# A change to a kernel

A Trainium2 kernel in raw Bass. Each change is traced through the code before it is run; then its result is given, and at the end why.

## The inputs

From the reference program:

~~~python
kernel_name = 'mk_decoder_preln_d1_seqx_r2_e878f8'
~~~

The reference program's inputs, by name, type and shape:

~~~text
x: float32 [16, 224, 512]
ctx_768: float32 [16, 750, 384]
mask_BxS2_bf1: bool [16, 750]
L0_attn_W_in: float32 [3072, 512]
L0_attn_b_in: float32 [3072]
L0_attn_W_out: float32 [512, 1024]
L0_attn_b_out: float32 [512]
L0_xattn_Wq: float32 [512, 512]
L0_xattn_Wk: float32 [384, 512]
L0_xattn_Wv: float32 [384, 512]
L0_xattn_Wo: float32 [512, 512]
L0_ffn_router_w: float32 [8, 512]
L0_ffn_wg: float32 [8, 512, 2048]
L0_ffn_wu: float32 [8, 512, 2048]
L0_ffn_wd: float32 [8, 2048, 512]
~~~

## The kernel

This version passes the check below. Parts that the changes do not touch are left out, as marked.

~~~python
import concourse.bass as bass
from concourse import mybir
from contextlib import ExitStack
import numpy as np
F32 = mybir.dt.float32
F32R = mybir.dt.float32r
I32 = mybir.dt.int32
U32 = mybir.dt.uint32
ALU = mybir.AluOpType
ACT = mybir.ActivationFunctionType
AX = mybir.AxisListType
B, T, D = 16, 224, 512
N = B * T
P = 128
HT = T // 2
KD = D // P
EPS = 1e-5
SH, SD = 16, 64
SG = SH // 4
SV = SH * SD
# ... lines 21 to 26 left out
def hold(e, gate, sem, value):
    e.wait_ge(sem, value)
    if not isinstance(value, int):
        e.sem_inc(gate, 1)
PAIRS = SH // 2
SLN_STEPS = 2 + 2 + 3 + 9 + 2
class Opening:
    def __init__(self, c, nc):
# ... lines 35 to 54 left out
        self.pt = {2 + i: place(f"x_pt{2 + i}", at + i * block, [KR, 3, 2 * T]) for i in range(2)}
# ... lines 56 to 60 left out
        self.pt[0] = place("x_pt0", 2 * W, [KR, 3, 2 * T])
        self.part = place("part", 2 * W + block, [KR, 2 * T])
        self.rz = place("x_rz", 2 * W + block + 2 * T, [P, T])
        self.ident = c.enter_context(nc.sbuf_tensor("ident", [P, P], F32))
        def sem(name):
            return c.enter_context(nc.semaphore(name))
# ... lines 67 to 71 left out
def self_attention(nc, x, ctx, cmask, w_in, b_in, w_out, b_out, w_q, w_k, w_v, router_w, cst, x1, x1n, obias, op):
    with ExitStack() as outer:
        def sb(stack, name, shape, dt=F32):
            return stack.enter_context(nc.sbuf_tensor(name, shape, dt))
        def sem(name):
            return outer.enter_context(nc.semaphore(name))
# ... lines 78 to 85 left out
        gate, const_loaded, x_loaded, ln = (sem(n) for n in ("gate", "const_loaded", "x_loaded", "ln"))
# ... lines 87 to 233 left out
        with ExitStack() as c:
# ... lines 235 to 244 left out
            pt = [sb(c, f"pt{i}", [HT, 2, 3 * HT]) for i in range(2)]
            yT_hi, yT_lo = (sb(c, n, [P, PAIRS, T], F32R) for n in ("yT_hi", "yT_lo"))
            pj = c.enter_context(nc.psum_tensor("pj", [P, 512], F32))
# ... lines 248 to 250 left out
            psY = c.enter_context(nc.psum_tensor("psY", [P, 512], F32))
# ... lines 252 to 261 left out
            def below(n, k):
                return isinstance(n, int) and n < k
# ... lines 264 to 270 left out
            with nc.Block() as block:
# ... lines 272 to 330 left out
                def _(pe):
                    def turn_x(b, h, o):
                        pe.wait_ge(ln, SLN_STEPS * b + SLN_STEPS)
                        for k in range(KD):
                            m = pe.transpose(o[:, k * HT:(k + 1) * HT], xt[:, h, k * P:(k + 1) * P], ident[0:HT, 0:HT])
                        m.then_inc(x_turned, 1)
# ... lines 337 to 343 left out
                    def project_v(part, h, o):
                        rows, cols = slice(h * HT, (h + 1) * HT), slice(2 * SV + part * 512, 2 * SV + part * 512 + 512)
                        for k in range(KD):
                            m = mm3(pe, o[0:HT, :], (xT_hi[:, k, rows], xT_lo[:, k, rows]),
                                    (win_hi[:, k, cols], win_lo[:, k, cols]), k == 0, k == KD - 1)
                        m.then_inc(v_full, 1)
                    def project_out(part, h, o):
                        rows = slice(h * HT, (h + 1) * HT)
                        for k in range(4 * part, 4 * part + 4):
                            m = mm3(pe, o[0:HT, :], (yT_hi[:, k, rows], yT_lo[:, k, rows]), (wout_hi[:, k, :], wout_lo[:, k, :]),
                                    k == 0, k == PAIRS - 1)
                        if part:
                            m.then_inc(o_full, 1)
                    def scores(t, par):
# ... lines 358 to 361 left out
                        for h in range(2):
                            n, q, to = HT * (h + 1), slice(h * HT, h * HT + HT), h * HT
                            for a, b_ in ((hi, hi), (hi, lo), (lo, hi)):
                                for hd in range(2):
                                    rows = slice(hd * SD, hd * SD + SD)
# ... lines 367 to 378 left out
                    def values(t, u, par):
                        pe.wait_ge(pt_ready, 2 * t + 2)
                        if not below(t, 1):
                            pe.wait_ge(y_ready, t)
                        for r in range(2):
                            for hd in range(2):
                                cols = (2 * u + hd) * SD
                                m = pe.matmul(psY[hd * SD:hd * SD + SD, r * HT:T], v[:, r, cols:cols + SD],
                                              pt[par][:, hd, r * T:T + r * HT], start=(r == 0), stop=(r == 1))
                        m.then_inc(y_full, 1)
# ... lines 389 to 459 left out
                def _(act):
# ... lines 461 to 471 left out
                    def out_v(n, part, h):
                        act.wait_ge(v_full, n + 1)
                        act.activation(v[:, h, part * 512:part * 512 + 512], pv[h][0:HT, :], ACT.Copy).then_inc(v_out, 1)
                    def exps(t, par):
                        for hd in range(2):
                            act.wait_ge(s_taken, 2 * t + hd + 1)
                            act.activation(pr[par][:, hd, 0:HT], pr[par][:, hd, 0:HT], ACT.Exp, bias=mx[par][:, hd, 0:1], scale=-1.0,
                                           accum_out=sums[par][:, hd, 0:1])
                            act.activation(pr[par][:, hd, HT:3 * HT], pr[par][:, hd, HT:3 * HT], ACT.Exp, bias=mx[par][:, hd, 1:2],
                                           scale=-1.0, accum_out=sums[par][:, hd, 1:2]).then_inc(p_ready, 1)
# ... lines 482 to 515 left out
                    def high_w(i):
                        act.wait_ge(op.w_loaded[i], 16)
                        act.activation((op.wq, op.wk, op.wv)[i][0][:], op.raws[i][:], ACT.Copy).then_inc(op.w_hi, 1)
# ... lines 519 to 524 left out
                def _(pool):
# ... lines 526 to 531 left out
                    def add_bias(b):
                        pool.wait_ge(xres_loaded, 16 * b + 16)
                        pool.tensor_tensor(xres[:], xres[:], obias[:].unsqueeze(1).to_broadcast((HT, 2, D)), ALU.add).then_inc(xres_ready, 1)
# ... lines 535 to 549 left out
                def _(dve):
# ... lines 551 to 562 left out
                    def rotate(t, u):
                        i, par = u % 4, u % 2
                        dve.wait_ge(turned, t + 1)
                        dve.tensor_tensor(qk[i][:], qk[i][:], qks[i][:], ALU.add).then_inc(rope, 1)
# ... lines 567 to 594 left out
                    def residual(b, h):
                        dve.wait_ge(xres_ready, b + 1)
                        dve.wait_ge(o_full, 2 * b + h + 1)
                        dve.tensor_tensor(xres[:, h, :], pv[h][0:HT, :], xres[:, h, :], ALU.add).then_inc(o_ready, 1)
# ... lines 599 to 650 left out
KB = 6
KR = S2 // KB
CD = C // P
XH, XD = 16, 32
HALF = S2 // 2
# ... lines 656 to 665 stand in the diff
U_LAST = [n for n in UNITS if n[0] not in "XC" and n not in ("Q0", "Q1", "K00", "K01", "V00", "V01", "V02", "V03")]
U_LAST = U_LAST + "M1_4 N0_14 N1_14 L_14 N0_15 N1_15 L_15".split()
BANKS = 3
class Bank:
    def __init__(self, at, b, per_batch):
        self.bank = at % BANKS
        self.n = at + b * per_batch
        self.before = at // BANKS + b * (per_batch // BANKS)
        self.after = self.before + 1
# ... lines 675 to 699 left out
def cross_attention(nc, x1, x1n, ctx, cmask, w_o, router_w, cst, x2, rows_w, logits, op):
    with ExitStack() as outer:
        def sb(stack, name, shape, dt=F32):
            return stack.enter_context(nc.sbuf_tensor(name, shape, dt))
        def sem(name):
            return outer.enter_context(nc.semaphore(name))
        wq, wk, wv, wo, ident, rw = op.wq, op.wk, op.wv, op.wo, op.ident, op.rw
        rwT = sb(outer, "rwT", [P, KD, E])
        with ExitStack() as c:
# ... lines 709 to 715 stand in the diff
            ones = sb(c, "x_ones", [KR, XD])
            valid = sb(c, "valid", [P, 1])
# ... lines 718 to 726 stand in the diff
            pj = [c.enter_context(nc.psum_tensor(f"x_pj{i}", [P, 512], F32)) for i in range(BANKS)]
            psS = c.enter_context(nc.psum_tensor("x_psS", [P, 2, 512], F32))
            psE = [c.enter_context(nc.psum_tensor(f"x_psE{i}", [P, 512], F32)) for i in range(2)]
            psYZ = c.enter_context(nc.psum_tensor("x_psYZ", [P, 512], F32))
            psY, psZ = psYZ[:, 0:T], psYZ[:, T:2 * T]
# ... lines 732 to 734 left out
            pj_full, hi_done, s_full, s_taken, m_split, valid_done = (
                sem("x_" + n) for n in ("pj_full", "hi_done", "s_full", "s_taken", "m_split", "valid_done"))
            st_full, exp_done, y_full, z_full, recip, y_ready, mask_step, parted, pt_summed = (
                sem("x_" + n) for n in ("st_full", "exp_done", "y_full", "z_full", "recip", "y_ready", "mask_step", "parted", "pt_summed"))
            rln, xr_ready, xr_stored = (sem("x_" + n) for n in ("rln", "xr_ready", "xr_stored"))
            newton = sem("x_newton")
            last_sum, last_out, last_added = (sem("x_" + n) for n in ("last_sum", "last_out", "last_added"))
# ... lines 742 to 744 left out
            q_placed = [sem(f"q_placed{j}") for j in range(2)]
# ... lines 746 to 752 left out
            def below(n, k):
                return isinstance(n, int) and n < k
            def k_mult(g):
                return 16 * (4 if g < 2 else 3)
            def max_placed(t, i):
                return 32 * t + 16 * i + 16
# ... lines 759 to 764 stand in the diff
                with e.Fori(2, B - 1) as b:
                    body(b, False, False)
                body(B - 1, False, True)
            with nc.Block() as block:
                @block.sync
                def _(sp):
# ... lines 771 to 795 left out
                    def place_k(t, b, g, units, heads=range(4)):
# ... lines 797 to 803 left out
                        for j in heads:
# ... lines 805 to 809 left out
                            rows = slice(32 * j, 32 * j + 32)
                            sp.dma_start(slot[0:32, :].bitcast(F32), src[0][rows, :].bitcast(F32)).then_inc(k_placed[j], 16)
                            sp.dma_start(slot[32:64, :].bitcast(F32), src[1][rows, :].bitcast(F32)).then_inc(k_placed[j], 16)
                            sp.dma_start(slot[64:96, :].bitcast(F32), src[0][rows, :].bitcast(F32)).then_inc(k_placed[j], 16)
                            if g < 2:
                                sp.dma_start(slot[96:97, :].bitcast(F32), mk[96:97, :]).then_inc(k_placed[j], 16)
                    def place_q(b, half, units, heads=range(4)):
                        if 0 in heads:
                            for u in units:
                                hold(sp, gate, pj_free[u.bank], u.after)
                            if not below(b, 1):
                                hold(sp, gate, st_full, 48 * b - 24 + 24 * half)
                        for j in heads:
# ... lines 823 to 829 stand in the diff
                    sp.wait_ge(op.n_stored, 16 * B)
                    place_q(0, 0, [unit_of(-1, "Q0"), unit_of(-1, "Q1")])
                    place_k(0, 0, 0, [unit_of(-1, "K00"), unit_of(-1, "K01")])
# ... lines 833 to 892 left out
                def _(pool):
                    for n, f in enumerate(fills):
                        pool.memset(f, 1.0).then_inc(filled, 1)
# ... lines 896 to 908 stand in the diff
                    def root(b, i):
                        k = NEWTON_STEPS * b
# ... lines 911 to 917 left out
                        pool.tensor_scalar(a, a, -0.5, 1.5, ALU.mult, ALU.add).then_inc(newton, 1)
# ... lines 919 to 935 left out
                def _(pe):
# ... lines 937 to 940 left out
                    def done(u):
                        pe.wait_ge(pj_free[u.bank], u.after)
                    def turn_x(u, b, h):
                        pe.wait_ge(x_loaded, 16 * b + 16)
                        o = bank(u)
                        for k in range(KD):
                            m = pe.transpose(o[:, k * HT:(k + 1) * HT], xt[:, h, k * P:(k + 1) * P], ident[0:HT, 0:HT])
                        m.then_inc(pj_full, 1)
                    def turn_ctx(u, b, k, s):
                        pe.wait_ge(c_loaded, 16 * b + 16)
                        o = bank(u)
                        for i in range(3):
                            m = pe.transpose(o[:, i * KR:(i + 1) * KR], ctxt[:, 3 * s + i, k * P:(k + 1) * P], ident[0:KR, 0:KR])
                        m.then_inc(pj_full, 1)
                    def project_q(u, i, *x_units):
                        for x in x_units:
                            done(x)
                        o, cols = bank(u), slice(i * P, (i + 1) * P)
                        for k in range(KD):
                            m = mm3(pe, o[:, 0:T], (wq[0][:, k, cols], wq[1][:, k, cols]), (xT[0][:, k, :], xT[1][:, k, :]),
                                    k == 0, k == KD - 1)
                        m.then_inc(pj_full, 1)
                    def project_k(u, g, s, *c_units):
                        for x in c_units:
                            done(x)
                        o, cols, rows = bank(u), slice(g * P, (g + 1) * P), KHALF[s]
# ... lines 967 to 970 left out
                    def project_v(u, half, r):
                        o, rows, cols = bank(u), slice(r * KR, (r + 1) * KR), slice(half * 256, half * 256 + 256)
                        for k in range(CD):
                            m = mm3(pe, o[0:KR, 0:256], (cT[0][:, k, rows], cT[1][:, k, rows]), (wv[0][:, k, cols], wv[1][:, k, cols]),
                                    k == 0, k == CD - 1)
                        m.then_inc(pj_full, 1)
                    def project_out(u, b, h):
                        pe.wait_ge(y_ready, 4 * b + 4)
                        o = bank(u)
                        for k in range(KD):
                            m = pe.matmul(o[0:HT, :], yT[:, k, h * HT:(h + 1) * HT], wo[:, k, :], start=(k == 0), stop=(k == KD - 1))
                        m.then_inc(pj_full, 1)
# ... lines 983 to 1020 left out
                    def values(t, g):
                        pe.wait_ge(exp_done, 12 * t + 12)
                        if not below(t, 1):
                            pe.wait_ge(y_ready, t)
                        for r in range(KB):
# ... lines 1026 to 1032 stand in the diff
                            pe.wait_ge(pt_summed, 4 * t + 3)
                            pe.wait_ge(last_sum, 1)
# ... lines 1035 to 1041 stand in the diff
                        m = pe.transpose(psYZ[:, k * E:(k + 1) * E], rw[:, k * P:(k + 1) * P], ident[0:E, 0:E])
                    m.then_inc(rw_turned, 1)
                    for h in range(2):
                        turn_x(unit_of(-1, f"X{h}"), 0, h)
                    for s in range(2):
                        for k in range(CD):
                            turn_ctx(unit_of(-1, f"C{k}{s}"), 0, k, s)
# ... lines 1049 to 1057 left out
                    def body(b, first, last):
                        t = 4 * b
                        old = not below(b, 2)
                        def U(name):
                            return unit_of(b, name)
                        def first_gap(g, j):
# ... lines 1064 to 1066 left out
                            elif j == 2:
# ... lines 1068 to 1071 left out
                                elif g == 2 and not last:
                                    turn_ctx(U("C00"), b + 1, 0, 0)
                                    turn_ctx(U("C10"), b + 1, 1, 0)
                                elif g == 3 and not last:
                                    project_v(U("V02"), 0, 2)
                            elif j == 3:
                                if g == 0 and not last:
                                    turn_x(U("X0"), b + 1, 0)
                                elif g == 1 and old:
                                    turn_rows(U("N1"), b - 2, 1)
                                elif g == 2 and not last:
                                    turn_ctx(U("C01"), b + 1, 0, 1)
# ... lines 1084 to 1110 stand in the diff
                                if g == 0:
                                    project_q(U("Q3"), 3)
                                elif g == 1:
                                    project_v(U("V13"), 1, 3)
                                    if old:
                                        turn_rows(U("N0"), b - 2, 0)
                                elif g == 2 and not last:
                                    project_q(U("Q0"), 0, U("X0"))
                                    turn_ctx(U("C20"), b + 1, 2, 0)
# ... lines 1120 to 1135 stand in the diff
                                pe.wait_ge(q_placed[g // 2], 192 * b + 192)
                            for j in range(4):
# ... lines 1138 to 1141 left out
                                if prev:
                                    if j in (0, 2):
                                        pe.wait_ge(m_placed, max_placed(n - 1, j // 2))
                                    shifted(n - 1, gp, j, (0, 1))
                                first_gap(g, j)
                                if prev:
                                    shifted(n - 1, gp, j, (2,))
                                scores(n, g, j, 1)
# ... lines 1150 to 1159 stand in the diff
                        if k == KD - 1:
                            m.then_inc(last_out, 1)
                    n, last = 4 * B, lambda name: unit_of(B - 1, name)
# ... lines 1163 to 1168 stand in the diff
                    turn_rows(last("N1_14"), B - 2, 1)
                    pe.wait_ge(m_placed, max_placed(n - 1, 1))
# ... lines 1171 to 1188 left out
                def _(act):
# ... lines 1190 to 1192 left out
                    def high_x(u, h):
                        o = full(u)
                        act.activation(xT[0][:, :, h * HT:(h + 1) * HT], o[:, 0:4 * HT].rearrange("p (k t) -> p k t", k=KD),
                                       ACT.Copy).then_inc(hi_done, 1)
                    def high_ctx(u, k, s):
                        o = full(u)
                        act.activation(cT[0][:, k, s * HALF:(s + 1) * HALF], o[:, 0:HALF], ACT.Copy).then_inc(hi_done, 1)
# ... lines 1200 to 1209 stand in the diff
                                act.wait_ge(k_placed[j], placed(b, g - 2) if g > 1 else placed(b - 1, g + 2))
                        o, cols = full(u), KHALF[s]
                        act.activation(kT[g % 2][0][:, cols], o[:, 0:cols.stop - cols.start], ACT.Copy).then_inc(hi_done, 1)
                    def out_v(u, half, r):
                        o = full(u)
                        act.activation(v[:, r, half * 256:half * 256 + 256], o[0:KR, 0:256], ACT.Copy).then_inc(pj_free[u.bank], 1)
                    def out_max(u, t, i):
# ... lines 1217 to 1219 left out
                        act.activation(m_row[:], o[0:8, 0:HT], ACT.Copy).then_inc(pj_free[u.bank], 1)
                    def mask(b, i):
                        if i == 0:
# ... lines 1223 to 1226 left out
                            act.activation(mk[:], mk8[:], ACT.Copy).then_inc(mask_step, 1)
                        elif i == 1:
                            act.wait_ge(valid_done, b + 1)
                            act.wait_ge(mask_step, 3 * b + 1)
                            act.activation(mk[96:97, :], mk[96:97, :], ACT.Copy, scale=BIG, bias=-BIG).then_inc(mask_step, 1)
                        else:
                            act.wait_ge(mask_step, 3 * b + 2)
                            act.activation(mk[96:97, :], mk[96:97, :], ACT.Copy, scale=valid[96:97, :]).then_inc(mask_step, 1)
                    def normalise(b, halves=range(2)):
# ... lines 1236 to 1241 left out
                        for h in halves:
                            act.activation(xr[:, h, :], xres[:, h, :], ACT.Identity, bias=lnw[:, 6 + h:7 + h],
                                           scale=lnw[:, 2 + h:3 + h]).then_inc(xr_ready, 1)
                    def out_rows(u, h):
                        o = full(u)
                        act.activation(xrT[h][:], o[:, 0:4 * HT].rearrange("p (k t) -> p k t", k=KD), ACT.Copy).then_inc(pj_free[u.bank], 1)
                    def out_logits(u, b):
# ... lines 1249 to 1261 stand in the diff
                    act.wait_ge(rw_turned, 1)
                    act.activation(rwT[:], psYZ[:, 0:KD * E].rearrange("p (k e) -> p k e", k=KD), ACT.Copy).then_inc(rw_out, 1)
                    for h in range(2):
                        high_x(unit_of(-1, f"X{h}"), h)
# ... lines 1266 to 1276 left out
                    def body(b, first, last):
                        t = 4 * b
                        old = not below(b, 2)
                        def U(name):
                            return unit_of(b, name)
                        def first_gap(g, j):
# ... lines 1283 to 1285 left out
                            elif j == 2:
# ... lines 1287 to 1290 left out
                                elif g == 2 and not last:
                                    high_ctx(U("C00"), 0, 0)
                                    high_ctx(U("C10"), 1, 0)
                                elif g == 3 and not last:
                                    out_v(U("V02"), 0, 2)
                            elif j == 3:
                                if g == 0 and not last:
                                    high_x(U("X0"), 0)
                                elif g == 1 and old:
                                    out_rows(U("N1"), 1)
                                elif g == 2 and not last:
# ... lines 1302 to 1314 stand in the diff
                                if g == 0:
                                    high_q(U("Q2"), b, 2)
                                elif g == 1:
# ... lines 1318 to 1327 stand in the diff
                                    high_q(U("Q3"), b, 3)
                                elif g == 1:
                                    out_v(U("V13"), 1, 3)
                                    if old:
                                        out_rows(U("N0"), 0)
                                elif g == 2 and not last:
                                    high_q(U("Q0"), b + 1, 0)
                                    high_ctx(U("C20"), 2, 0)
                                elif g == 3 and not last:
                                    out_v(U("V03"), 0, 3)
                                out_max(U(f"M0_{g}"), t + g, 0)
                            else:
# ... lines 1340 to 1345 stand in the diff
                                    if not last:
                                        mask(b + 1, 1)
# ... lines 1348 to 1370 stand in the diff
                    normalise(B - 1, [0])
                    out_rows(unit_of(B - 1, "N0_15"), 0)
                    out_logits(unit_of(B - 1, "L_15"), B - 1)
                @block.vector
                def _(dve):
                    def any_key(b):
                        dve.wait_ge(mask_step, 3 * b + 1)
                        dve.tensor_reduce(valid[:], mk[:], AX.X, ALU.max).then_inc(valid_done, 1)
                    def hi_ready(b, name):
                        dve.wait_ge(hi_done, split_no(b, name) + 1)
# ... lines 1381 to 1386 left out
                    def low_ctx(b, k, s):
# ... lines 1388 to 1390 left out
                        dve.tensor_tensor(cT[1][:, k, cols], pj[u.bank][:, 0:HALF], cT[0][:, k, cols].bitcast(F32),
                                          ALU.subtract).then_inc(pj_free[u.bank], 1)
# ... lines 1393 to 1399 stand in the diff
                        hi_ready(b, f"K{g}{s}")
                        dve.tensor_tensor(kT[g % 2][1][:, cols], pj[u.bank][:, 0:cols.stop - cols.start],
                                          kT[g % 2][0][:, cols].bitcast(F32), ALU.subtract).then_inc(pj_free[u.bank], 1)
                    def maximum(t, j, h):
                        dve.wait_ge(s_full, 8 * t + 2 * j + h + 1)
                        dve.tensor_reduce(mx[:, j, h:h + 1], psS[0:HT, :, 0:376], AX.XY, ALU.max).then_inc(s_taken, 1)
# ... lines 1406 to 1412 left out
                    def invert(t, i):
                        dve.wait_ge(z_full, t + 1)
                        cols = slice(i * HT, i * HT + HT)
                        dve.reciprocal(rz[:, cols], psZ[:, cols]).then_inc(recip, 1)
# ... lines 1417 to 1421 left out
                    def residual(u, b, h):
                        dve.wait_ge(xres_loaded, 16 * b + 16)
                        dve.wait_ge(pj_full, u.n + 1)
                        dve.tensor_tensor(xres[:, h, :], pj[u.bank][0:HT, :], xres[:, h, :], ALU.add).then_inc(pj_free[u.bank], 1)
                    def router_norm(b, part, units=None):
# ... lines 1427 to 1435 left out
                        elif part == 1:
# ... lines 1437 to 1440 left out
                            dve.tensor_scalar(w, mv[:, :, 1], EPS, None, ALU.add).then_inc(rln, 1)
                        elif part == 2:
# ... lines 1443 to 1445 left out
                            dve.tensor_scalar(y.bitcast(I32), y.bitcast(I32), -1.0, float(0x5F3759DF), ALU.mult, ALU.add).then_inc(rln, 1)
# ... lines 1447 to 1456 left out
                    def body(b, first, last):
                        t = 4 * b
                        old = not below(b, 2)
                        def U(name):
                            return unit_of(b, name)
                        def first_gap(g, j):
                            n, pprev = t + g, not (first and g < 2)
                            if j == 0:
                                if g == 1 and not last:
                                    low_x(b, 1)
                                elif g == 2 and not first:
                                    residual(U("O0"), b - 1, 0)
# ... lines 1469 to 1474 stand in the diff
                                if pprev:
                                    out_y(n - 2, (g + 2) % 4, U("O1") if g == 2 and not first else None)
                                if g == 2 and not last:
                                    low_ctx(b, 2, 0)
                        def second_gap(g, j):
                            n, pprev = t + g, not (first and g < 2)
                            nxt, ng = not (last and g == 3), (g + 1) % 4
                            if j == 0:
                                if nxt:
                                    low_k(b, ng, 0)
                                if g == 3 and not last:
                                    low_ctx(b, 2, 1)
# ... lines 1487 to 1494 stand in the diff
                                split_max(n, 0)
                                if g == 0:
                                    low_q(b, 2)
# ... lines 1498 to 1500 left out
                                elif g == 3 and not first:
                                    router_norm(b - 1, 1)
                                if pprev:
                                    invert(n - 2, 1)
                                if g == 2 and not last:
                                    low_q(b, 0)
                            else:
                                split_max(n, 1)
                                if g == 0 and not last:
                                    low_x(b, 0)
                                elif g == 1 and not last:
                                    any_key(b + 1)
                                elif g == 2 and not last:
                                    low_ctx(b, 0, 1)
                                    low_q(b, 1)
# ... lines 1516 to 1525 left out
                    def root(n):
                        a, y, w, shift = (lnw[:, 2 * i:2 * i + 2] for i in range(4))
                        for i in range(3):
# ... lines 1529 to 1533 left out
                            dve.scalar_tensor_tensor(y, a, 1.5, y, ALU.add, ALU.mult).then_inc(rln, 1)
# ... lines 1535 to 1537 left out
                    def normalise(b, halves, count):
                        dve.wait_ge(xr_stored, 16 * b)
                        for h in halves:
                            dve.tensor_scalar(xr[:, h, :], xres[:, h, :], lnw[:, 2 + h:3 + h], lnw[:, 6 + h:7 + h], ALU.mult,
                                              ALU.add).then_inc(count, 1)
                    n = 4 * B
                    root(RLN_STEPS * (B - 1))
                    normalise(B - 2, range(2), xr_ready)
                    for i in range(2):
# ... lines 1547 to 1553 stand in the diff
                    dve.wait_ge(xres_loaded, 16 * B)
                    for h in range(2):
                        dve.wait_ge(last_out, h + 1)
                        dve.tensor_tensor(xres[:, h, :], psS[0:HT, h, :], xres[:, h, :], ALU.add).then_inc(last_added, 1)
                    router_norm(B - 1, 0)
                    for part in range(1, 3):
# ... lines 1560 to 1564 left out
                    dve.tensor_copy(xrT[1][:], pj[u.bank][:, 0:4 * HT].rearrange("p (k t) -> p k t", k=KD)).then_inc(pj_free[u.bank], 1)
BF16 = mybir.dt.bfloat16
F = 2048
CAP = int(1.25 * N / E)
SLOT_TILES = -(-CAP // P)
REST = CAP - (SLOT_TILES - 1) * P
# ... lines 1571 to 1575 left out
FT = F // P
# ... lines 1577 to 1601 left out
def experts(nc, out, w_g, w_u, w_d, cst, rows_w, logits):
    with ExitStack() as c:
        def sb(name, shape, dt=F32):
            return c.enter_context(nc.sbuf_tensor(name, shape, dt))
        def sem(name):
            return c.enter_context(nc.semaphore(name))
        def psum(name):
            return c.enter_context(nc.psum_tensor(name, [P, 512], F32))
# ... lines 1610 to 1647 left out
        S = {n: sem("e_" + n) for n in names}
# ... lines 1649 to 1653 left out
        CH = CAP // 2
        halves = (slice(0, CH), slice(CH, CAP))
        split = (slice(0, CH), slice(CH, CAP - REST))
# ... lines 1657 to 1659 left out
        def below(n, k):
            return isinstance(n, int) and n < k
# ... lines 1662 to 1669 left out
        with nc.Block() as block:
# ... lines 1671 to 1723 left out
            def _(pool):
# ... lines 1725 to 1740 left out
                def expert(e, last):
                    pool.wait_ge(tabled, 2 * e + 2 if below(e, 2) else 6)
                    pool.tensor_copy(sidx[:], rows_of(scatter_rows, e)).then_inc(S["sidx"], 1)
                    for t in range(SLOT_TILES):
                        rows, k, cols, end = rows_now(t)
# ... lines 1746 to 1762 left out
                    for t in range(SLOT_TILES):
                        hold(pool, S["gate"], S["y_out"], SLOT_TILES * e + t + 1)
                        rows, _, cols, end = rows_now(t)
# ... lines 1766 to 1892 left out
            def _(act):
# ... lines 1894 to 1896 left out
                def step(n, e, f, next_=True, turned=None):
                    i, half = f % 2, FT // 2 * e + f // 2
# ... lines 1899 to 1951 left out
            def _(dve):
# ... lines 1953 to 1956 left out
                def done(ins):
                    nonlocal k
                    k += 1
                    ins.then_inc(step, 1)
                    dve.wait_ge(step, k)
# ... lines 1962 to 2033 left out
                def values(cols, i, v):
                    n = (cols.stop - cols.start) // B
                    shape = (HT, n, B, SLOT_TILES)
                    token = const(C_TOK + v * NT + i * B, B)[0:HT].unsqueeze(1).unsqueeze(3).to_broadcast(shape)
                    done(dve.tensor_tensor(value[:, i, cols, v, :].rearrange("p (e b) t -> p e b t", b=B),
                                           onehi[:, i, cols, :].rearrange("p (e b) t -> p e b t", b=B), token, ALU.mult))
# ... lines 2040 to 2167 left out
~~~

## The check

Each version is built for the chip and then run in the instruction-level simulator with its race detector on. The run must end, and the outputs must be finite and agree with the reference within bounds. A version can fail by a data race, a semaphore race, a deadlock, NaN or inf, wrong values, a read of memory that it has not written, or a refusal by the build. The simulator fills memory that was never written with NaN and refuses most reads of bytes that still belong to an earlier tile.

## Change 1, to the kernel above

~~~diff
--- before.py
+++ after.py
@@ -656,10 +656,10 @@
 KHALF = (slice(0, 374), slice(374, 750))
 SHALF = (slice(0, 376), slice(374, 750))
 BIG = float(2.0 ** 100)
-UNITS = ("K10 V04 M1_0 K11 Q2 V05 Q3 M0_0 X0 X1 "
+UNITS = ("K10 M1_0 K11 Q2 V05 Q3 M0_0 X0 X1 V04 "
          "K20 V10 M1_1 K21 V11 V12 V13 N0 M0_1 N1 O0 L "
-         "K30 M1_2 O1 K31 V14 V15 C00 C10 Q0 C20 M0_2 C01 Q1 C11 "
-         "K00 C21 V00 M1_3 K01 V01 V02 V03 M0_3").split()
+         "K30 M1_2 K31 O1 C00 C10 Q0 C20 M0_2 C01 Q1 C11 V14 V15 "
+         "K00 C21 M1_3 K01 V01 V02 V03 M0_3 V00").split()
 U_PRE = "X0 X1 C00 C10 C20 C01 C11 C21 Q0 Q1 K00 K01 V00 V01 V02 V03".split()
 U_FIRST = [n for n in UNITS if n not in ("M1_0", "O0", "O1", "N0", "N1", "L")]
 U_SECOND = [n for n in UNITS if n not in ("N0", "N1", "L")]
@@ -709,7 +709,7 @@
             xt, xres, ctxt, q_st, mk8 = op.xt, op.xres, op.ctxt, op.q_st, op.mk8
             xT = [sb(c, f"x_xT{i}", [P, KD, T], F32R) for i in range(2)]
             cT = [sb(c, f"cT{i}", [P, CD, S2], F32R) for i in range(2)]
-            qT = [sb(c, f"qT{i}", [P, KD, T], F32R) for i in range(2)]
+            qT = [sb(c, f"qT{i}", [P, 2, T], F32R) for i in range(2)]
             kT = [[sb(c, f"kT{p}{i}", [P, S2], F32R) for i in range(2)] for p in range(2)]
             k_st = [sb(c, f"k_st{i}", [P, S2], F32R) for i in range(8)]
             v = sb(c, "x_v", [KR, KB, D])
@@ -718,9 +718,11 @@
             mk = sb(c, "mk", [P, S2])
             mx = sb(c, "x_mx", [HT, 4, 2])
             m_parts, m_row = sb(c, "m_parts", [HT, 2, 8], F32R), sb(c, "m_row", [8, HT], F32R)
-            pt = [op.pt[0], sb(c, "x_pt1", [KR, 3, 2 * T]), op.pt[2], op.pt[3]]
+            pt_first = [op.pt[0], sb(c, "x_pt0_odd", [KR, 3, 2 * T])]
+            pt_other = [sb(c, "x_pt1", [KR, 3, 2 * T]), op.pt[2], op.pt[3]]
             part, yT, rz = op.part, op.yT, op.rz
-            ptsum = [sb(c, f"ptsum{i}", [KR, T]) for i in range(8)]
+            sum_first = [sb(c, f"ptsum0_{i}", [KR, T]) for i in range(2)]
+            sum_other = [sb(c, f"ptsum{i}", [KR, T]) for i in range(1, 4)]
             xr = sb(c, "x_xr", [HT, 2, D])
             xrT = [sb(c, "x_xrT0", [P, KD, HT]), op.xrT1]
             stats, mv, lnw = sb(c, "x_stats", [HT, 2, 6]), sb(c, "x_mv", [HT, 2, 2]), sb(c, "x_lnw", [HT, 8])
@@ -759,6 +761,10 @@
             fills = [ones[:]] + [k[96:99, :].bitcast(F32) for k in k_st]
             def placed(b, g):
                 return 224 * b + (64, 128, 176, 224)[g]
+            def pt(g, j):
+                return pt_other[j - 1] if j else pt_first[g % 2]
+            def ptsum(g, j):
+                return sum_other[j - 1] if j else sum_first[g % 2]
             def all_batches(e, body):
                 body(0, True, False)
                 body(1, False, False)
@@ -823,7 +829,7 @@
                             rows = slice(32 * j, 32 * j + 32)
                             for s, p in enumerate((0, 0, 1)):
                                 sp.dma_start(q_st[32 * s:32 * s + 32, 8 * half + j:8 * half + 8:4, :].bitcast(F32),
-                                             qT[p][rows, 2 * half:2 * half + 2, :].bitcast(F32)).then_inc(q_placed[half], 16)
+                                             qT[p][rows, :, :].bitcast(F32)).then_inc(q_placed[half], 16)
                     load_x(1, unit_of(-1, "X1"))
                     sp.dma_start(wo[:], w_o.rearrange("(k p) n -> p k n", p=P)).then_inc(wo_loaded, 16)
                     sp.wait_ge(op.stored, 16 * B)
@@ -896,13 +902,15 @@
                         pool.wait_ge(filled, n + 1)
                     def sum_blocks(t, g, heads=range(4)):
                         for j in heads:
-                            n, out = 4 * t + j, ptsum[4 * (g % 2) + j]
+                            n, out, p = 4 * t + j, ptsum(g, j), pt(g, j)
                             pool.wait_ge(exp_done, 3 * n + 3)
-                            pool.tensor_tensor(part[:], pt[j][:, 0, :], pt[j][:, 1, :], ALU.add).then_inc(parted, 1)
+                            pool.tensor_tensor(part[:], p[:, 0, :], p[:, 1, :], ALU.add).then_inc(parted, 1)
                             pool.wait_ge(parted, 2 * n + 1)
-                            pool.tensor_tensor(part[:], part[:], pt[j][:, 2, :], ALU.add).then_inc(parted, 1)
+                            pool.tensor_tensor(part[:], part[:], p[:, 2, :], ALU.add).then_inc(parted, 1)
                             if j == 0 and not below(t, 2):
                                 hold(pool, gate, z_full, t - 1)
+                            elif j == 1 and not below(t, 1):
+                                hold(pool, gate, z_full, t)
                             pool.wait_ge(parted, 2 * n + 2)
                             pool.tensor_tensor(out[:], part[:, 0:T], part[:, T:2 * T], ALU.add).then_inc(pt_summed, 1)
                             pool.wait_ge(pt_summed, n + 1)
@@ -1026,7 +1034,7 @@
                             for j in range(4):
                                 head = 4 * g + j
                                 m = pe.matmul(psY[32 * j:32 * j + 32, 0:T], v[:, r, head * XD:(head + 1) * XD],
-                                              pt[j][:, r // 2, (r % 2) * T:(r % 2 + 1) * T], start=(r == 0), stop=(r == KB - 1))
+                                              pt(g, j)[:, r // 2, (r % 2) * T:(r % 2 + 1) * T], start=(r == 0), stop=(r == KB - 1))
                         m.then_inc(y_full, 1)
                     def totals(t, g):
                         if isinstance(t, int) and t == 4 * B - 1:
@@ -1035,7 +1043,7 @@
                         else:
                             pe.wait_ge(pt_summed, 4 * t + 4)
                         for j in range(4):
-                            m = pe.matmul(psZ[32 * j:32 * j + 32, 0:T], ones[:], ptsum[4 * (g % 2) + j][:], start=True, stop=True)
+                            m = pe.matmul(psZ[32 * j:32 * j + 32, 0:T], ones[:], ptsum(g, j)[:], start=True, stop=True)
                         m.then_inc(z_full, 1)
                     pe.wait_ge(op.rw_loaded, 16)
                     for k in range(KD):
@@ -1084,27 +1092,23 @@
                         def second_gap(g, j):
                             n, prev, pprev = t + g, not (first and g == 0), not (first and g < 2)
                             if j == 0:
-                                if g == 0:
-                                    project_v(U("V04"), 0, 4)
-                                elif g == 1:
+                                if pprev:
+                                    values(n - 2, (g + 2) % 4)
+                                    totals(n - 2, g)
+                                if g == 1:
                                     project_v(U("V10"), 1, 0)
                                 elif g == 3 and not last:
                                     turn_ctx(U("C21"), b + 1, 2, 1)
-                                    project_v(U("V00"), 0, 0)
                                 if prev:
                                     turn_max(U(f"M1_{g}"), n - 1, 1)
-                                if g == 2 and not first:
-                                    project_out(U("O1"), b - 1, 1)
                             elif j == 1:
-                                if pprev:
-                                    totals(n - 2, g)
                                 if g == 0:
                                     project_q(U("Q2"), 2)
                                 elif g == 1:
                                     project_v(U("V11"), 1, 1)
                                 elif g == 2:
-                                    project_v(U("V14"), 1, 4)
-                                    project_v(U("V15"), 1, 5)
+                                    if not first:
+                                        project_out(U("O1"), b - 1, 1)
                                 elif not last:
                                     project_v(U("V01"), 0, 1)
                             elif j == 2:
@@ -1120,16 +1124,23 @@
                                 elif g == 3 and not last:
                                     project_v(U("V03"), 0, 3)
                             else:
-                                if g == 0 and not last:
-                                    turn_x(U("X1"), b + 1, 1)
+                                if g == 0:
+                                    if not last:
+                                        turn_x(U("X1"), b + 1, 1)
+                                    project_v(U("V04"), 0, 4)
                                 elif g == 1:
                                     if not first:
                                         project_out(U("O0"), b - 1, 0)
                                     if old:
                                         route(U("L"), U("N0"), U("N1"))
-                                elif g == 2 and not last:
-                                    project_q(U("Q1"), 1)
-                                    turn_ctx(U("C11"), b + 1, 1, 1)
+                                elif g == 2:
+                                    if not last:
+                                        project_q(U("Q1"), 1)
+                                        turn_ctx(U("C11"), b + 1, 1, 1)
+                                    project_v(U("V14"), 1, 4)
+                                    project_v(U("V15"), 1, 5)
+                                elif not last:
+                                    project_v(U("V00"), 0, 0)
                         for g in range(4):
                             n, prev, gp = t + g, not (first and g == 0), (g + 3) % 4
                             if g % 2 == 0:
@@ -1150,10 +1161,9 @@
                                 second_gap(g, j)
                             if prev:
                                 if g == 1:
-                                    done(U("V05"))
+                                    done(U("V04"))
                                 elif g == 3:
                                     done(U("V15"))
-                                values(n - 1, gp)
                     all_batches(pe, body)
                     def last_project(h, k):
                         m = pe.matmul(psS[0:HT, h, :], yT[:, k, h * HT:(h + 1) * HT], wo[:, k, :], start=(k == 0), stop=(k == KD - 1))
@@ -1163,6 +1173,7 @@
                     turn_max(last("M1_4"), n - 1, 1)
                     pe.wait_ge(m_placed, max_placed(n - 1, 0))
                     shifted(n - 1, 3, 0, range(3))
+                    values(n - 2, 2)
                     totals(n - 2, 2)
                     turn_rows(last("N0_14"), B - 2, 0)
                     shifted(n - 1, 3, 1, range(3))
@@ -1200,10 +1211,12 @@
                     def high_q(u, b, i):
                         if i == 0:
                             act.wait_ge(valid_done, b + 1)
-                        if i in (0, 2) and not below(b, 1):
-                            act.wait_ge(q_placed[i // 2], 192 * b)
+                        if i == 0 and not below(b, 1):
+                            act.wait_ge(q_placed[1], 192 * b)
+                        elif i == 2:
+                            act.wait_ge(q_placed[0], 192 * b + 192)
                         o = full(u)
-                        act.activation(qT[0][:, i, :], o[:, 0:T], ACT.Copy, scale=valid[:, 0:1]).then_inc(hi_done, 1)
+                        act.activation(qT[0][:, i % 2, :], o[:, 0:T], ACT.Copy, scale=valid[:, 0:1]).then_inc(hi_done, 1)
                     def high_k(u, b, g, s):
                         if s == 0 and not below(4 * b + g, 2):
                             for j in range(4):
@@ -1249,13 +1262,13 @@
                         o = full(u)
                         dst = logits[:, 2 * b:2 * b + 2, :] if isinstance(b, int) else logits[:, bass.ds(2 * b, 2), :]
                         act.activation(dst, o[0:HT, 0:2 * E].rearrange("p (h e) -> p h e", h=2), ACT.Copy).then_inc(pj_free[u.bank], 1)
-                    def exps(t, j, units):
+                    def exps(t, g, j, units):
                         n = 4 * t + j
                         if 0 in units and not below(t, 1):
                             act.wait_ge(pt_summed, n - 3)
                         for i in units:
                             act.wait_ge(st_full, 3 * n + i + 1)
-                            act.activation(pt[j][:, i, :], psE[(j + i) % 2][0:KR, 0:2 * T], ACT.Exp,
+                            act.activation(pt(g, j)[:, i, :], psE[(j + i) % 2][0:KR, 0:2 * T], ACT.Exp,
                                            scale=XD ** -0.5).then_inc(exp_done, 1)
                     for i in range(3):
                         mask(0, i)
@@ -1302,13 +1315,10 @@
                                     high_ctx(U("C01"), 0, 1)
                         def second_gap(g, j):
                             if j == 0:
-                                if g == 0:
-                                    out_v(U("V04"), 0, 4)
-                                elif g == 1:
+                                if g == 1:
                                     out_v(U("V10"), 1, 0)
                                 elif g == 3 and not last:
                                     high_ctx(U("C21"), 2, 1)
-                                    out_v(U("V00"), 0, 0)
                                 if not (first and g == 0):
                                     out_max(U(f"M1_{g}"), t + g - 1, 1)
                             elif j == 1:
@@ -1318,10 +1328,7 @@
                                     out_v(U("V11"), 1, 1)
                                     if not last:
                                         mask(b + 1, 0)
-                                elif g == 2:
-                                    out_v(U("V14"), 1, 4)
-                                    out_v(U("V15"), 1, 5)
-                                elif not last:
+                                elif g == 3 and not last:
                                     out_v(U("V01"), 0, 1)
                             elif j == 2:
                                 if g == 0:
@@ -1340,6 +1347,7 @@
                                 if g == 0:
                                     if not last:
                                         high_x(U("X1"), 1)
+                                    out_v(U("V04"), 0, 4)
                                     if old:
                                         normalise(b - 2)
                                 elif g == 1:
@@ -1348,23 +1356,28 @@
                                         mask(b + 1, 2)
                                     if old:
                                         out_logits(U("L"), b - 2)
-                                elif g == 2 and not last:
-                                    high_q(U("Q1"), b + 1, 1)
-                                    high_ctx(U("C11"), 1, 1)
+                                elif g == 2:
+                                    if not last:
+                                        high_q(U("Q1"), b + 1, 1)
+                                        high_ctx(U("C11"), 1, 1)
+                                    out_v(U("V14"), 1, 4)
+                                    out_v(U("V15"), 1, 5)
+                                elif not last:
+                                    out_v(U("V00"), 0, 0)
                         for g in range(4):
                             n, prev = t + g, not (first and g == 0)
                             for j in range(4):
                                 if prev:
-                                    exps(n - 1, j, range(3) if j == 3 else (0, 1))
+                                    exps(n - 1, (g + 3) % 4, j, range(3) if j == 3 else (0, 1))
                                 first_gap(g, j)
                                 if prev and j < 3:
-                                    exps(n - 1, j, (2,))
+                                    exps(n - 1, (g + 3) % 4, j, (2,))
                                 second_gap(g, j)
                     all_batches(act, body)
                     n = 4 * B
                     out_max(unit_of(B - 1, "M1_4"), n - 1, 1)
                     for j in range(4):
-                        exps(n - 1, j, range(3))
+                        exps(n - 1, 3, j, range(3))
                     for h in range(2):
                         out_rows(unit_of(B - 1, f"N{h}_14"), h)
                     out_logits(unit_of(B - 1, "L_14"), B - 2)
@@ -1393,7 +1406,7 @@
                     def low_q(b, i):
                         u = unit_of(b, f"Q{i}")
                         hi_ready(b, f"Q{i}")
-                        dve.scalar_tensor_tensor(qT[1][:, i, :], pj[u.bank][:, 0:T], valid[:, 0:1], qT[0][:, i, :].bitcast(F32),
+                        dve.scalar_tensor_tensor(qT[1][:, i % 2, :], pj[u.bank][:, 0:T], valid[:, 0:1], qT[0][:, i % 2, :].bitcast(F32),
                                                  ALU.mult, ALU.subtract).then_inc(pj_free[u.bank], 1)
                     def low_k(b, g, s):
                         u, cols = unit_of(b, f"K{g}{s}"), KHALF[s]
@@ -1469,6 +1482,8 @@
                             elif j == 2:
                                 if pprev:
                                     invert(n - 2, 0)
+                                if g == 2 and not first:
+                                    residual(U("O1"), b - 1, 1)
                             elif j == 3:
                                 if g == 0:
                                     low_q(b, 3)
@@ -1487,8 +1502,6 @@
                                 if g == 3 and not first:
                                     router_norm(b - 1, 0, [U(f"O{h}") for h in range(2)])
                             elif j == 1:
-                                if g == 2 and not first:
-                                    residual(U("O1"), b - 1, 1)
                                 if nxt:
                                     low_k(b, ng, 1)
                             elif j == 2:
@@ -1547,7 +1560,7 @@
                         invert(n - 2, i)
                     out_y(n - 2, 2)
                     dve.wait_ge(exp_done, 3 * 4 * n)
-                    dve.tensor_reduce(ptsum[7][:], pt[3][:].rearrange("p a (s t) -> p t (a s)", s=2), AX.X, ALU.add).then_inc(last_sum, 1)
+                    dve.tensor_reduce(ptsum(3, 3)[:], pt(3, 3)[:].rearrange("p a (s t) -> p t (a s)", s=2), AX.X, ALU.add).then_inc(last_sum, 1)
                     for i in range(2):
                         invert(n - 1, i)
                     out_y(n - 1, 3)
~~~

### Trace

1. Inventory, in diff order.
- UNITS: V04 moves behind X1, O1 behind K31, V14 V15 behind C11, V00 to the end. This sets unit numbers and the three `x_pj` banks.
- `qT` shrinks from 4 slots to 2; its DMA reads both slots, `high_q` and `low_q` use `i % 2`, with new `q_placed` waits in `high_q`.
- `pt` gets a second buffer for head 0 only; `ptsum` goes from 8 to 5 buffers, both behind helper functions.
- Pool: `sum_blocks` gains a hold on `z_full` at j == 1.
- PE: `values` is delayed to `n - 2` and runs with `totals` in second_gap j == 0; V04, V14, V15, V00 and O1 move; the tail gains `values(n - 2, 2)`.
- ACT: the evacuations move to match; `exps` takes `g`.
- DVE: `residual` of O1 moves to first_gap j == 2 of g == 2; the tail reduce uses the new names.

2. Space. `qT` gives back 2 * 2 * 224 * 4 = 3584 bytes per partition and `ptsum` 3 * 896 = 2688. `x_pt0_odd` takes 3 * 448 * 4 = 5376. The net is 896 bytes less, so this closes.

3. Does the PE issue order match UNITS? g = 0 ends with M0_0, X0, then `turn_x(U("X1"), ...)` and `project_v(U("V04"), 0, 4)`. g = 2 has O1 in second_gap 1, C00 C10, Q0 C20, M0_2, C01, then Q1, C11, V14, V15. g = 3 ends with V00. The list says the same. The last body drops X, C, Q0 and Q1 but keeps V04, V14 and V15, as the code does. The list still holds 45 names, a multiple of 3. ACT follows the same sequence, and the relative order of X, C, K and Q behind `hi_done` is unchanged.

4. Is a half of `qT` overwritten before its DMA has read it? Q2 of batch b takes slot 0 after `act.wait_ge(q_placed[0], 192 * b + 192)`; one half is 4 heads * 3 DMAs * 16 = 192, so this is the full count. Q0 of batch b+1 waits for `q_placed[1]` at 192 * (b + 1), also full. `low_q` follows `hi_done`, hence the same wait. For b = 0 the DMA of half 0 needs only Q0 and Q1, so no cycle arises. The destination slice names two heads and the source two slots. Closed.

5. `pt` with delayed `values`. In group g, ACT writes t = n-1 while PE reads t = n-2. Head 0 alternates by parity. Head 1: `exps` waits for `st_full` of head 1, and those matmuls are issued after second_gap(g, 0), where `values(n - 2, ...)` sits. The Trainium skill's TensorE page states that MATMULs start and complete in program order, so that `st_full` value implies the reads are done. Heads 2 and 3 come later still. In the tail, `values(n - 2, 2)` stands before `shifted(n - 1, 3, 1, ...)`. Closed.

6. `ptsum`. Head 0 alternates and holds for `z_full` t - 1. Heads 1 to 3 are single, and the new hold at j == 1 waits for `z_full` t, meaning `totals(t - 1)` has finished. For t = 5 it needs five totals, the fifth being t = 4, issued at second_gap j == 0 of the group in which t = 5 is being summed; that one needs only the sums of t = 4. No cycle. In the tail, the DVE write of `ptsum(3, 3)` follows `invert(n - 2, i)`, which waited for `z_full`. Closed.

7. `psYZ`. `values(n - 2)` waits for `y_ready` n - 2, so `out_y(n - 3)` is done, and `invert(n - 3, 1)` precedes it on DVE. `totals` follows the completed accumulation. O1 needs `y_ready` 4b, reached in g = 1 by `out_y`. Closed.

8. `v`. Half 0 is read by groups 0 and 1, now at g = 2 and g = 3 in second_gap 0; V01, V02, V03 and V00 come after that. Half 1 is read at g = 0 and g = 1 of the next batch, and V10 follows `values` in g = 1. `done(U("V04"))` and `done(U("V15"))` precede the readers. Closed for `v`.

9. The other operand of `project_v` is `cT`. Which batch does it hold when V14 and V15 run? `rows = slice(r * KR, (r + 1) * KR)` with KR = 125 gives 500:625 for V14 and 625:750 for V15. HALF is 375, and `high_ctx` writes `cT[0][:, k, s * HALF:(s + 1) * HALF]`, so s = 1 covers 375:750. There is one `cT` pair, with no batch parity.

10. Batch 0, g = 2, by hand. First_gap 3: PE issues `turn_ctx(U("C01"), b + 1, 0, 1)`, the context of batch 1. Second_gap 3: Q1, then `turn_ctx(U("C11"), b + 1, 1, 1)`, then V14 and V15, which belong to batch 0. Earlier, V14 and V15 ran in second_gap 1, before C00; that PE order protected `cT`, because `high_ctx` waits only in `full(u)` for its own transpose.

11. Does any wait order V14 against the C11 writes? The sequence C01 Q1 C11 V14 V15 on three banks makes V14 reuse C01's bank, V15 Q1's and K00 C11's. So V14 waits for C01's release and V15 for Q1's; `project_v` has no `done` of its own. ACT starts `high_ctx(U("C11"), 1, 1)` once C11 is in `pj_full`, which PE raises before V14. Its write of `cT[0][:, 1, 375:750]` and V14's read of `cT[0][:, 1, 500:625]` overlap with no semaphore in either direction. The same holds for V15 at 625:750, since ACT handles C11 after Q1. DVE's low part of C11 is no better ordered; its call stands in lines left out, but the ACT write settles the race.

12. Consequence for values. C01 is released only after its high and low parts are written, so V14 certainly reads batch 1's context for k = 0, and half 1 of `v` mixes two batches at r = 4 and r = 5. Heads 8 to 15 would be wrong in every batch but the last. V04, also moved, reads rows 500:625 in g = 0, before any C unit of the next batch, and is safe.

13. Weighing. The `qT`, `pt` and `ptsum` reuse closes, with no deadlock found. V14 and V15 now stand behind the transposes that refill `cT`. The k = 1 overlap between ACT and PE is unordered on every schedule and already occurs in batch 0, so the race detector should meet it before outputs are compared. The wrong values of step 12 stand second. The forecast is failure by a data race on `cT`.

Verdict before the run: it fails with a data race (chance of passing: 3 in 100).

### Result

The version failed with a data race.

~~~text
RaceCondition: Single-core race (core 0)
WRITE(cT0) without proper synchronization with prior op READ(cT0) which is PE instruction #8126, but this WRITE is only synchronized with PE instructions through #8121.
Prior Instruction I-6636 :  PE Matmult out=[dt.float32@x_pj2_set:[[512, 125], [1, 256]]] in=[dt.float32r@wv1_56_set+768:[[1536, 128], [1, 256]], dt.float32r@cT0_set+1250:[[2250, 128], [1, 125]]] start_tensor_calc=False stop_tensor_calc=False tile_size=(128, 128) tile_position=(0, 0) 
Current Instruction I-9561 : ACT Activation wait:S[x_pj_full]>=44 out=[dt.float32r@cT0_set+1125:[[2250, 128], [1, 375]]] in=[dt.float32@x_pj1_set:[[512, 128], [1, 375]], 0, 1, 0] func=ActivationFunctionType.Copy  update:S[x_hi_done]++1
~~~

## Trying a fix

Step 11 found this race. The read at `cT0+1250` is V14's `k == 1` matmul into `x_pj2`; the write at `cT0+1125` is `high_ctx` of C11 from `x_pj1`, with `x_pj_full>=44`. V14 and V15 must again precede C01, in PE, ACT and `UNITS`.

~~~diff
--- before.py
+++ after.py
@@ -659,5 +659,5 @@
 UNITS = ("K10 M1_0 K11 Q2 V05 Q3 M0_0 X0 X1 V04 "
          "K20 V10 M1_1 K21 V11 V12 V13 N0 M0_1 N1 O0 L "
-         "K30 M1_2 K31 O1 C00 C10 Q0 C20 M0_2 C01 Q1 C11 V14 V15 "
+         "K30 M1_2 K31 V14 V15 O1 C00 C10 Q0 C20 M0_2 C01 Q1 C11 "
          "K00 C21 M1_3 K01 V01 V02 V03 M0_3 V00").split()
 U_PRE = "X0 X1 C00 C10 C20 C01 C11 C21 Q0 Q1 K00 K01 V00 V01 V02 V03".split()
@@ -1108,4 +1108,6 @@
                                     project_v(U("V11"), 1, 1)
                                 elif g == 2:
+                                    project_v(U("V14"), 1, 4)
+                                    project_v(U("V15"), 1, 5)
                                     if not first:
                                         project_out(U("O1"), b - 1, 1)
@@ -1138,6 +1140,4 @@
                                         project_q(U("Q1"), 1)
                                         turn_ctx(U("C11"), b + 1, 1, 1)
-                                    project_v(U("V14"), 1, 4)
-                                    project_v(U("V15"), 1, 5)
                                 elif not last:
                                     project_v(U("V00"), 0, 0)
@@ -1329,4 +1329,7 @@
                                     if not last:
                                         mask(b + 1, 0)
+                                elif g == 2:
+                                    out_v(U("V14"), 1, 4)
+                                    out_v(U("V15"), 1, 5)
                                 elif g == 3 and not last:
                                     out_v(U("V01"), 0, 1)
@@ -1361,6 +1364,4 @@
                                         high_q(U("Q1"), b + 1, 1)
                                         high_ctx(U("C11"), 1, 1)
-                                    out_v(U("V14"), 1, 4)
-                                    out_v(U("V15"), 1, 5)
                                 elif not last:
                                     out_v(U("V00"), 0, 0)
~~~

V14 and V15 now precede the transposes of C00 to C21, so every ACT refill of `cT` waits for a later PE unit. The list keeps 45 names. In a middle batch O1 reuses K31's bank, released in the DVE's second gap 1, and Q0 still waits for O1, so no cycle appears. Half 1 of `v` is last read in g = 1. The remaining risk is a fault in the `pt`, `ptsum` or `qT` reuse that the race hid; it looks small. Chance of passing: 85 in 100.

The patched version passed the check.

The run confirms that the patched version has no race or wrong value that the check sees; it was not run on a chip. The patch cures the fault, and gives up the later place of V14 and V15. "must again precede C01" is too strong: the need is that C01's write follow their reads, which a wait before it could also give, in a unit order where V14 and V15 need no bank that this write releases. In change 1's order V14 reuses C01's bank (step 11), so by those bank waits such a wait would deadlock. The order V14 V15 O1 was not tested alone, and the forecast's bank waits rest on left-out lines. Second gap 2 of g = 2, before C01, looks like another place.

## Why change 1 failed

The rule, from the message and the Trainium skill's overview page: separate engines are ordered only by semaphores. `cT` has one copy, so a refill needs a wait that covers the last PE read of the old batch in the bytes that it writes. The first kernel issued V14 and V15 before C00, so each later C unit's wait implied their reads were done, since matmuls complete in order (TensorE page). A chip would be harmed: the refill is unordered against a live read of the old batch's context (not run).

The trace in hindsight. The forecast before the first run was right. Step 11 decided it, with steps 9 and 10, and these hold. The wrong k = 0 reads of steps 12 and 13 rest on the release wait inside `bank`, which is left out; the run stopped at the race, so the wrong values were never seen. The patched version lacks that fault too, because V14 and V15 precede C00. It leaves the `qT`, `pt`, `ptsum` and delayed `values` changes alone, so its pass agrees in the simulator with the closures in steps 4 to 8, though it settles nothing about a chip.

To carry over. When a matmul is moved later in a software pipeline, check each operand it reads for a single-buffered refill: the refill must wait, directly or through a chain of waits, for the completion of a PE matmul or transpose issued at or after the last read of those bytes.
